# A change to a kernel

A Trainium2 kernel in raw Bass. Each change is traced through the code before it is run; then its result is given, and at the end why.

## The inputs

From the reference program:

~~~python
kernel_name = 'mk_dlrm_tower_d1_rec_r8_455df3'
~~~

The reference program's inputs, by name, type and shape:

~~~text
dense_ctx: float32 [2048, 16]
ids: int32 [2048, 27]
tbl_0: float32 [1000, 128]
tbl_1: float32 [1250, 128]
tbl_2: float32 [125000, 128]
tbl_3: float32 [1250, 128]
tbl_4: float32 [1250, 128]
tbl_5: float32 [1000, 128]
tbl_6: float32 [12500, 128]
tbl_7: float32 [12500, 128]
tbl_8: float32 [1000, 128]
tbl_9: float32 [1250, 128]
tbl_10: float32 [1250, 128]
tbl_11: float32 [12500, 128]
tbl_12: float32 [1000, 128]
tbl_13: float32 [1250, 128]
tbl_14: float32 [1000, 128]
tbl_15: float32 [1000, 128]
tbl_16: float32 [1250, 128]
tbl_17: float32 [1000, 128]
tbl_18: float32 [1250, 128]
tbl_19: float32 [12500, 128]
tbl_20: float32 [1250, 128]
tbl_21: float32 [1000, 128]
tbl_22: float32 [12500, 128]
tbl_23: float32 [12500, 128]
tbl_24: float32 [12500, 128]
tbl_25: float32 [12500, 128]
tbl_26: float32 [1250, 128]
W_top1: float32 [367, 512]
b_top1: float32 [512]
W_top2: float32 [512, 256]
b_top2: float32 [256]
W_top3: float32 [256, 1]
~~~

## The kernel

This version passes the check below.

~~~python
import concourse.bass as bass
from concourse import mybir
from contextlib import ExitStack
P = 128
BATCH = 2048
NF = 27
ST = 4
NS = BATCH // (ST * P)
TABLE_ROWS = [1000, 1250, 125000, 1250, 1250, 1000, 12500, 12500, 1000, 1250, 1250, 12500, 1000, 1250, 1000, 1000,
              1250, 1000, 1250, 12500, 1250, 1000, 12500, 12500, 12500, 12500, 1250]
HOT = [f for f in range(NF) if TABLE_ROWS[f] == 1000] + [26, 20]
HALF = 18
COLD = [f for f in range(NF) if f not in HOT and f != HALF] + [HALF]
SLOTS = COLD + HOT
NH, NC = len(HOT), len(COLD)
TABLES = HOT + [HALF]
NT = len(TABLES)
CR = 125
CHUNKS = [TABLE_ROWS[f] // CR for f in TABLES]
FROM = [sum(CHUNKS[:h]) for h in range(NT + 1)]
NCH = FROM[NH]
NX = CHUNKS[NH]
CH = max(CHUNKS)
KINDS = sorted(set(CHUNKS))
CR0 = 112
NDIST = (NF - 1) // 2
JC = 9
KC = NF // JC
KP = JC * NDIST
ND = 16
D0 = P - KP
D1 = ND - D0
KROWS = [P, KP + D1 + 1, KP]
H1, H2 = 512, 256
M1, M2 = H1 // P, H2 // P
SC = P // 2
WN = 2 * NF
SG = 32
BS = 8
NB_DOT = SG // BS
RP = NF - 1
SR = NF * RP + 1 + NDIST
TG = 4
NG = -(-NC // TG)
BACK = 3
NGX = (NC - 1) // TG
PART_ROWS = [TG * BACK, NC - 1 - TG * BACK]
ROWS_IN = [0, 1, 2, 0]
NI = 4
NO = 4
NB = 4
PLACE = [h % NB for h in range(NH)] + [3]
BEFORE = [max([g for g in range(h) if PLACE[g] == PLACE[h]], default=-1) for h in range(NT)]
LAG1 = 2
LAG2 = 3
STORED = 16 * (4 + 2)
assert ST == 4 and LAG1 < LAG2 < ST and NCH % NO == 0 and NH % 2 == 0 and NX == 10 and NGX == BACK + 1 == NG - 1
def pair_rows():
    rows = []
    for j in range(NF):
        for d in range(1, NDIST + 1):
            if j + d < NF:
                of = j, j + d
            elif j < NF - 1:
                of = j + 1, j + d - RP
            else:
                of = 0, NDIST + d
            a, b = SLOTS[of[0]], SLOTS[of[1]]
            hi, lo = max(a, b), min(a, b)
            rows.append(hi * (hi - 1) // 2 + lo)
    return rows
def dlrm_tower(nc, x):
    fp32, f32r, i32 = mybir.dt.float32, mybir.dt.float32r, mybir.dt.int32
    ALU = mybir.AluOpType
    ACT = mybir.ActivationFunctionType
    with ExitStack() as ctx:
        def sb(name, shape, dt=fp32):
            return ctx.enter_context(nc.sbuf_tensor(name, shape, dt))
        def ps(name, shape):
            return ctx.enter_context(nc.psum_tensor(name, shape, fp32))
        def sem(name):
            return ctx.enter_context(nc.semaphore(name))
        eT = sb("eT", [P, 2, P // 2, NF + NH, 2])
        table_hi = sb("table_hi", [CR, FROM[NT], P], f32r)
        table_lo = sb("table_lo", [CR, FROM[NT], P], f32r)
        rows = [sb(f"rows{i}", [P, NC, P]) for i in range(max(ROWS_IN) + 1)]
        hot_ids = [sb(f"hot_ids{i}", [P, ST * P], i32) for i in range(NI)]
        half_ids = sb("half_ids", [P, ST * P], i32)
        onehot = sb("onehot", [CR, NO, ST * P], f32r)
        row_number = sb("row_number", [P, len(KINDS), CH])
        cold_ids = sb("cold_ids", [P, NS * ST, NC], i32)
        ident = sb("ident", [P, P])
        dots = [sb(f"dots{i}", [P, WN, SG]) for i in range(2)]
        zT = [sb(f"zT{i}", [P, KC, P]) for i in range(2)]
        w1 = sb("w1", [P, KC, H1])
        w2 = sb("w2", [P, M1, H2])
        w3 = sb("w3", [P, M2])
        b2 = sb("b2", [P, M2])
        h1 = sb("h1", [P, M1, P])
        h2 = sb("h2", [P, M2, P])
        results = sb("results", [1, 2, P])
        y = [results[:, i, :] for i in range(2)]
        places = [dots[0][0:CR, :, :].rearrange("p i g -> p (i g)"), dots[1][0:CR, :, :].rearrange("p i g -> p (i g)"),
                  w2[0:CR, :, :].rearrange("p c n -> p (c n)"), w1[0:CR, :, :].rearrange("p c n -> p (c n)")]
        staging = [places[PLACE[h]][:, 0:CHUNKS[h] * P].rearrange("p (c d) -> p c d", d=P) for h in range(NT)]
        scratch = [nc.dram_tensor(f"dots_scratch{i}", (SR, P), fp32, kind="Internal").ap() for i in range(2)]
        ps_hot = [ps(f"ps_hot{i}", [P, ST * P]) for i in range(2)]
        ps_tr = [ps(f"ps_tr{i}", [P, TG, P]) for i in range(2)]
        ps_dot = [ps(f"ps_dot{i}", [P, ST * P]) for i in range(2)]
        ps_h1 = ps("ps_h1", [P, M1, P])
        ps_h2 = ps("ps_h2", [P, 4, P])
        last_h1 = [ps_hot[0][:, 0:P], ps_hot[1][:, 0:P], ps_tr[0][:, 0, :], ps_tr[1][:, 0, :]]
        last_h2 = [ps_dot[0][:, 0:P], ps_h1[:, 0, :]]
        banks = [ps_hot[0], ps_hot[1], ps_dot[0], ps_dot[1]]
        cold_ids_ready = [sem(f"cold_ids_ready{part}") for part in range(2)]
        hot_ids_ready = [sem(f"hot_ids_ready{i}") for i in range(NI)]
        raw_ready = [sem(f"raw_ready{h}") for h in range(NT)]
        first_ready = [sem(f"first_ready{part}") for part in range(2)]
        w1_ready = sem("w1_ready")
        w2_ready = sem("w2_ready")
        w3_ready = sem("w3_ready")
        b2_ready = sem("b2_ready")
        dense_ready = [sem(f"dense_ready{i}") for i in range(2)]
        row_number_ready = sem("row_number_ready")
        ident_zero = sem("ident_zero")
        ident_ready = sem("ident_ready")
        cleared = sem("cleared")
        hi_ready = sem("hi_ready")
        lo_ready = sem("lo_ready")
        onehot_ready = sem("onehot_ready")
        onehot_used = sem("onehot_used")
        half_ids_ready = sem("half_ids_ready")
        half_onehot_ready = sem("half_onehot_ready")
        half_onehot_used = sem("half_onehot_used")
        half_read = sem("half_read")
        hot_read = [sem(f"hot_read{i}") for i in range(2)]
        rows_ready = [[sem(f"rows_ready{t}_{part}") for part in range(2)] for t in range(ST)]
        transposed = [sem(f"transposed{t}") for t in range(ST)]
        tr_read = [sem(f"tr_read{i}") for i in range(2)]
        dot_done = sem("dot_done")
        dot_read = [sem(f"dot_read{i}") for i in range(2)]
        dots_stored = [sem(f"dots_stored{i}") for i in range(2)]
        z_ready = [sem(f"z_ready{i}") for i in range(2)]
        l1_done = sem("l1_done")
        h1_ready = sem("h1_ready")
        l2_done = sem("l2_done")
        h2_ready = sem("h2_ready")
        l3_done = sem("l3_done")
        l1_part_done = sem("l1_part_done")
        h1_part_ready = [sem(f"h1_part_ready{i}") for i in range(2)]
        l2_part_done = sem("l2_part_done")
        h2_part_ready = sem("h2_part_ready")
        y_ready = sem("y_ready")
        y_stored = [sem(f"y_stored{i}") for i in range(2)]
        z_last = [sem(f"z_last{c}") for c in range(KC)]
        sync_waited = sem("sync_waited")
        block = ctx.enter_context(nc.Block())
        def tile(n, t):
            return ST * n + t
        def uses(n, t):
            return (ST // 2) * n + t // 2
        def column0(t):
            return NH * (t // 2)
        def bank_reads(n, t, k):
            return 2 * tile(n, t) + k // 2
        def copy_products(copy, i, k):
            of = banks[k][:, 0:BS * WN].rearrange("p (g w) -> p w g", w=WN)
            return copy(dots[i][:, :, BS * k:BS * k + BS], of)
        def landed(n, part, final):
            return 16 * (PART_ROWS[part] * (n + 1) + (final and part == 1))
        def groups(final):
            return NG if final else NGX
        def tr_pair(t, g, final):
            return (groups(final) * t + g) % 2
        def bank_uses(n, t, g, final):
            return (NGX * ST // 2) * n + (groups(final) * t + g) // 2
        def banks_through(n, t, pair, final):
            return (NGX * ST // 2) * n + (groups(final) * (t + 1) + 1 - pair) // 2
        def hot_uses(n, h):
            return (NH // 2) * n + h // 2
        def ids_uses(n, h):
            return len(range(h % NI, NH, NI)) * n + h // NI
        def chunks(h):
            return range(FROM[h], FROM[h + 1])
        def parts(h):
            return 2 if h == 0 else 1
        def part_of(h, part):
            size = CHUNKS[h] // parts(h)
            return size * part, size * (part + 1)
        def splits(h, part=1):
            return part + 1 if h == 0 else h + 2
        def in_table(table, h, part):
            a, b = part_of(h, part)
            return table[:, FROM[h] + a:FROM[h] + b]
        def halves(n, c):
            return NX * (2 * n + c)
        def behind(n, t, lag):
            return (n, t - lag) if t >= lag else (n - 1, ST + t - lag)
        LAST = [(NS - 1, t) for t in range(ST)]
        def group(g):
            return range(TG * g, min(TG * g + TG, NC))
        def load_table(engine, h, part=0):
            a, b = part_of(h, part)
            of = x["hot"][h].rearrange("(p c) d -> p c d", p=CR)
            for at in (slice(0, CR0), slice(CR0, CR)):
                engine.dma_start(staging[h][at, a:b], of[at, a:b])\
                      .then_inc(raw_ready[h] if h else first_ready[part], 16)
        def store_dots(engine, i, groups):
            for s in groups:
                c, b = s // 2, s % 2
                at = SC * c + b
                to = scratch[i][1:1 + NF * RP, SG * s:SG * s + SG].rearrange("(j i) g -> j i g", i=RP)
                engine.dma_start(to, dots[i][at:at + WN - 1:2, NF * b + 1:NF * b + NF, :]).then_inc(dots_stored[i], 16)
        def store_first(engine, i, b):
            to = scratch[i][1 + NF * RP:SR, :].rearrange("i (c b g) -> c b i g", b=2, g=SG)[:, b]
            engine.dma_start(to, dots[i][b:b + SC + 1:SC, NF * b + NF - NDIST:NF * b + NF, :])\
                  .then_inc(dots_stored[i], 16)
        def load_pairs(engine, i, c, signal):
            pairs = bass.AP(scratch[i].tensor, (JC * c * (RP + 1) + 1) * P, [[(RP + 1) * P, JC], [P, NDIST], [1, P]])
            engine.dma_start(zT[i][0:KP, c, :], pairs).then_inc(signal, 16)
        @block.sync
        def _(sp):
            def wait(signal, count):
                sp.wait_ge(signal, count)
                sp.sem_inc(sync_waited, 1)
            def load_hot_ids(n, h):
                ids = x["hot_ids"][h:h + 1, bass.ds(n * (ST * P), ST * P)].rearrange("a s -> (a s)")
                sp.dma_start(hot_ids[h % NI][:, :], ids.partition_broadcast(P))\
                  .then_inc(hot_ids_ready[h % NI], 16)
            def load_half_ids(n):
                ids = x["hot_ids"][NH:NH + 1, bass.ds(n * (ST * P), ST * P)].rearrange("a s -> (a s)")
                sp.dma_start(half_ids[:, :], ids.partition_broadcast(P)).then_inc(half_ids_ready, 16)
            def load_weights():
                sp.wait_ge(lo_ready, splits(NH))
                at = 0
                for c in range(KC):
                    k = KROWS[c] - (c == 1)
                    sp.dma_start(w1[0:k, c, :], x["w1"][at:at + k, :]).then_inc(w1_ready, 16)
                    at += k
                bias_row = w1[KROWS[1] - 1:KROWS[1], 1, :]
                sp.dma_start(bias_row, x["b1"].rearrange("(a n) -> a n", a=1)).then_inc(w1_ready, 16)
                with nc.allow_non_contiguous_dma(reason="256 weights onto the partitions, once"):
                    sp.dma_start(w3[:, :], x["w3"].rearrange("(m p) o -> p (m o)", p=P)).then_inc(w3_ready, 16)
                    sp.dma_start(b2[:, :], x["b2"].rearrange("(m p) -> p m", p=P)).then_inc(b2_ready, 16)
                sp.dma_start(w2[:, :, :], x["w2"].rearrange("(c p) n -> p c n", p=P)).then_inc(w2_ready, 16)
                sp.wait_ge(cleared, 2)
            def supertile(n, first=False, final=False):
                for h in range(NI, NH):
                    if first:
                        sp.wait_ge(lo_ready, splits(BEFORE[h]))
                        load_table(sp, h)
                    wait(onehot_ready, NCH * n + FROM[h - NI + 1])
                    load_hot_ids(n, h)
                if first:
                    sp.wait_ge(lo_ready, splits(BEFORE[NH]))
                    load_table(sp, NH)
                    load_weights()
                if not final:
                    wait(onehot_ready, NCH * (n + 1))
                for t in range(ST):
                    i = t % 2
                    end = final and t == ST - 1
                    samples = bass.ds(tile(n, t) * P, P)
                    wait(z_ready[i], 16 * KC * uses(n, t))
                    wait(dot_read[0], 2 * tile(n, t) + 2)
                    wait(dot_read[1], 2 * tile(n, t) + 2)
                    store_dots(sp, i, range(2) if end else range(4))
                    for b in range(1 if end else 2):
                        store_first(sp, i, b)
                    if not (first and t == 0):
                        wait(l1_done, tile(n, t) - 1)
                    sp.dma_start(zT[i][KP:P, 0, :], x["dense"][0:D0, samples]).then_inc(dense_ready[i], 16)
                    sp.dma_start(zT[i][KP:KP + D1, 1, :], x["dense"][D0:ND, samples]).then_inc(dense_ready[i], 16)
                    if not final:
                        load_hot_ids(n + 1, t)
                    if not final and t == 2:
                        wait(half_onehot_ready, halves(n, 2))
                        load_half_ids(n + 1)
                    wait(dots_stored[i], STORED * (uses(n, t) + 1))
                    for c in range(KC):
                        if not end:
                            load_pairs(sp, i, c, z_ready[i])
                        elif c != 1:
                            load_pairs(sp, i, c, z_last[c])
            sp.dma_start(cold_ids[:, 0:ST, :], x["cold_ids"][:, 0:ST, :]).then_inc(cold_ids_ready[0], 16)
            load_hot_ids(0, 0)
            load_table(sp, 0, 1)
            load_hot_ids(0, 1)
            load_table(sp, 2)
            load_hot_ids(0, 2)
            load_hot_ids(0, 3)
            load_half_ids(0)
            sp.dma_start(cold_ids[:, ST:, :], x["cold_ids"][:, ST:, :]).then_inc(cold_ids_ready[1], 16)
            supertile(0, first=True)
            with sp.Fori(1, NS - 1) as n:
                supertile(n)
            supertile(NS - 1, final=True)
            for i in range(2):
                sp.wait_ge(y_stored[i], 16 * (ST // 2) * NS)
                sp.wait_ge(dots_stored[i], STORED * (ST // 2) * NS)
        @block.gpsimd
        def _(pool):
            pool.iota(row_number[:, 0, :], pattern=[[1, CH]], base=0, channel_multiplier=KINDS[0],
                      allow_small_or_imprecise_dtypes=True).then_inc(row_number_ready, 1)
            pool.iota(row_number[:, 1, :], pattern=[[1, CH]], base=0, channel_multiplier=KINDS[1],
                      allow_small_or_imprecise_dtypes=True).then_inc(row_number_ready, 1)
            pool.memset(ident[:, :], 0.0).then_inc(ident_zero, 1)
            pool.wait_ge(ident_zero, 1)
            pool.affine_select(out=ident[:, :], in_=ident[:, :], compare_op=ALU.not_equal, fill=1.0, base=0,
                               pattern=[[-1, P]], channel_multiplier=1).then_inc(ident_ready, 1)
            for k in range(NS * ST):
                n, t = k // ST, k % ST
                if k in (0, ST):
                    pool.wait_ge(cold_ids_ready[k // ST], 16)
                final = n == NS - 1
                n0, t0 = max([(m, u) for m in range(NS) for u in range(ST) if ROWS_IN[u] == ROWS_IN[t] and (m, u) < (n, t)],
                             default=(-1, 0))
                for f in range(NC if final else NC - 1):
                    g = f // TG
                    if f % TG == 0 and n0 >= 0 and g < groups(n0 == NS - 1):
                        pool.wait_ge(transposed[t0], NGX * n0 + g + 1)
                    pool.indirect_dma_start(
                        out=rows[ROWS_IN[t]][:, f, :], out_offset=None, in_=x["cold"][f][:, :],
                        in_offset=bass.IndirectOffsetOnAxis(ap=cold_ids[:, k, f:f + 1], axis=0),
                    ).then_inc(rows_ready[t][g // BACK], 16)
        @block.vector
        def _(dve):
            def split_low(h, part=0):
                a, b = part_of(h, part)
                dve.wait_ge(hi_ready, splits(h, part))
                dve.tensor_tensor(in_table(table_lo, h, part), staging[h][:, a:b], in_table(table_hi, h, part),
                                  ALU.subtract).then_inc(lo_ready, 1)
            def half_onehots(n, c, pairs):
                dve.wait_ge(half_ids_ready, 16 * (n + 1))
                for j in pairs:
                    if c == 0 and j < NO:
                        dve.wait_ge(onehot_used, NCH * n + NCH - NO + j + 1)
                    elif j >= NO:
                        dve.wait_ge(half_onehot_used, halves(n, c) + 2 * (j - NO + 1))
                    elif j == 0:
                        dve.wait_ge(half_onehot_used, halves(n, c))
                    for b in range(2):
                        k = 2 * j + b
                        row = row_number[0:CR, KINDS.index(CHUNKS[NH]), k:k + 1]
                        dve.tensor_scalar(onehot[:, j % NO, 2 * P * b:2 * P * b + 2 * P],
                                          half_ids[0:CR, 2 * P * c:2 * P * c + 2 * P], row, None, ALU.is_equal)\
                           .then_inc(half_onehot_ready, 1)
            def supertile(n, first=False, final=False):
                if not first:
                    dve.wait_ge(half_onehot_used, halves(n, 0))
                for h in range(NH):
                    if first:
                        split_low(h)
                    dve.wait_ge(hot_ids_ready[h % NI], 16 * (ids_uses(n, h) + 1))
                    for c in chunks(h):
                        if first and h == 0 and c == part_of(0, 1)[0]:
                            split_low(0, 1)
                        if not (first and c < NO):
                            dve.wait_ge(onehot_used, NCH * n + c - NO + 1)
                        k = c - FROM[h]
                        row = row_number[0:CR, KINDS.index(CHUNKS[h]), k:k + 1]
                        dve.tensor_scalar(onehot[:, c % NO, :], hot_ids[h % NI][0:CR, :], row, None,
                                          ALU.is_equal).then_inc(onehot_ready, 1)
                if first:
                    split_low(NH)
                if not final:
                    half_onehots(n, 0, range(NX // 2))
                for t in range(ST):
                    i = t % 2
                    for g in range(groups(final)):
                        if tr_pair(t, g, final) == 1:
                            f = group(g)
                            dve.wait_ge(transposed[t], NGX * n + g + 1)
                            if not (first and t == 0):
                                dve.wait_ge(dot_done, NB_DOT * (tile(n, t) - 1))
                            at = column0(t) + f[0]
                            dve.tensor_copy(eT[:, i, :, at:at + len(f), :],
                                            ps_tr[1][:, 0:len(f), :].rearrange("d f (q b) -> d q f b", b=2))\
                               .then_inc(tr_read[1], 1)
                    if not final and t == 1:
                        half_onehots(n, 1, range(NO))
                    dve.wait_ge(dots_stored[i], STORED * uses(n, t))
                    for k in (0, 2):
                        dve.wait_ge(dot_done, NB_DOT * tile(n, t) + k + 1)
                        copy_products(dve.tensor_copy, i, k).then_inc(dot_read[0], 1)
                    if not final and t == 1:
                        half_onehots(n, 1, range(NO, NX // 2))
            for i in range(2):
                dve.memset(zT[i][96:P, 1, :], 1.0).then_inc(cleared, 1)
            for i in range(2):
                dve.memset(ps_dot[i][:, :], 0.0).then_inc(cleared, 1)
            dve.wait_ge(row_number_ready, 2)
            supertile(0, first=True)
            with dve.Fori(1, NS - 1) as n:
                supertile(n)
            supertile(NS - 1, final=True)
            for m in range(2, M1):
                dve.wait_ge(l1_part_done, m + 1)
                dve.tensor_scalar(h1[:, m, :], last_h1[m], 0.0, None, ALU.max).then_inc(h1_part_ready[1], 1)
        @block.scalar
        def _(act):
            def split_high(h, part=0):
                a, b = part_of(h, part)
                act.wait_ge(raw_ready[h] if h else first_ready[part], 32)
                act.copy(in_table(table_hi, h, part), staging[h][:, a:b]).then_inc(hi_ready, 1)
            def half_out(n, c):
                act.wait_ge(half_onehot_used, halves(n, c) + NX)
                if c:
                    act.wait_ge(dot_done, NB_DOT * (tile(n, 1) + 1))
                at = column0(2 * c) + NC - 1
                act.copy(eT[:, :, :, at, :], ps_hot[0][:, 0:2 * P].rearrange("d (i q b) -> d i q b", i=2, b=2))\
                   .then_inc(half_read, 1)
            def hidden1(n, t):
                act.wait_ge(l1_done, tile(n, t) + 1)
                act.activation(h1[:, :, :], ps_h1[:, :, :], ACT.Relu).then_inc(h1_ready, 1)
            def hidden2(n, t):
                act.wait_ge(l2_done, tile(n, t) + 1)
                for m in range(M2):
                    act.activation(h2[:, m, :], ps_h2[:, m, :], ACT.Relu, bias=b2[:, m:m + 1]).then_inc(h2_ready, 1)
            def output(n, t, ending=False):
                act.wait_ge(l3_done, tile(n, t) + 1)
                if ending:
                    act.wait_ge(y_stored[t % 2], 16 * uses(n, t))
                elif not (isinstance(n, int) and tile(n, t) == 0):
                    before = behind(n, t, 1)
                    act.wait_ge(y_stored[before[1] % 2], 16 * (uses(*before) + 1))
                act.copy(y[t % 2], ps_h2[0:1, M2, :]).then_inc(y_ready, 1)
            def store_y(n, t):
                act.wait_ge(y_ready, tile(n, t) + 1)
                act.dma_start(x["y"][bass.ds(tile(n, t) * P, P), :].rearrange("s o -> o s"), y[t % 2])\
                   .then_inc(y_stored[t % 2], 16)
            def products_out(n, t):
                i = t % 2
                act.wait_ge(dots_stored[i], STORED * uses(n, t))
                for k in (1, 3):
                    act.wait_ge(dot_done, NB_DOT * tile(n, t) + k + 1)
                    copy_products(act.copy, i, k).then_inc(dot_read[1], 1)
            def transposed_out(n, t, g, first):
                f = group(g)
                act.wait_ge(transposed[t], NGX * n + g + 1)
                if not (first and t == 0):
                    act.wait_ge(dot_done, NB_DOT * (tile(n, t) - 1))
                at = column0(t) + f[0]
                act.copy(eT[:, t % 2, :, at:at + len(f), :],
                         ps_tr[0][:, 0:len(f), :].rearrange("d f (q b) -> d q f b", b=2)).then_inc(tr_read[0], 1)
            def supertile(n, first=False, final=False):
                if not first:
                    act.wait_ge(dot_done, NB_DOT * ST * n)
                for h in range(NH):
                    act.wait_ge(onehot_used, NCH * n + FROM[h + 1])
                    act.copy(eT[:, :, :, NC + h:NC + h + NH + 1:NH, :],
                             ps_hot[h % 2][:, :].rearrange("d (a i q b) -> d i q a b", a=2, i=2, b=2))\
                       .then_inc(hot_read[h % 2], 1)
                    if first and h + NB < NH:
                        split_high(h + NB)
                    if first and h == BEFORE[NH]:
                        split_high(NH)
                if not final:
                    half_out(n, 0)
                for t in range(ST):
                    end = final and t == ST - 1
                    own = [g for g in range(groups(final)) if tr_pair(t, g, final) == 0]
                    for g in own:
                        if not (end and g >= BACK):
                            transposed_out(n, t, g, first)
                    if first and t == LAG2:
                        act.wait_ge(b2_ready, 16)
                    if not (first and t < LAG2):
                        hidden2(*behind(n, t, LAG2))
                    if not (first and t < LAG1):
                        hidden1(*behind(n, t, LAG1))
                    for g in own:
                        if end and g >= BACK:
                            transposed_out(n, t, g, first)
                    if not (first and t < LAG2):
                        output(*behind(n, t, LAG2))
                    products_out(n, t)
                    if not final and t == 1:
                        half_out(n, 1)
                    if not (first and t < LAG2):
                        store_y(*behind(n, t, LAG2))
            load_table(act, 0, 0)
            load_table(act, 1)
            load_table(act, 3)
            split_high(0, 0)
            split_high(0, 1)
            for h in range(1, NB):
                split_high(h)
            supertile(0, first=True)
            with act.Fori(1, NS - 1) as n:
                supertile(n)
            supertile(NS - 1, final=True)
            act.wait_ge(dot_read[0], 2 * ST * NS)
            act.wait_ge(dot_read[1], 2 * ST * NS)
            act.wait_ge(z_ready[1], 16 * KC * uses(*LAST[ST - 1]))
            store_dots(act, 1, range(2, 4))
            store_first(act, 1, 1)
            hidden2(*LAST[1])
            hidden1(*LAST[2])
            output(*LAST[1])
            store_y(*LAST[1])
            act.wait_ge(dots_stored[1], STORED * (uses(*LAST[3]) + 1))
            load_pairs(act, 1, 1, z_last[1])
            hidden2(*LAST[2])
            output(*LAST[2], ending=True)
            store_y(*LAST[2])
            for m in range(2):
                act.wait_ge(l1_part_done, m + 1)
                act.activation(h1[:, m, :], last_h1[m], ACT.Relu).then_inc(h1_part_ready[0], 1)
            for m in range(M2):
                act.wait_ge(l2_part_done, m + 1)
                act.activation(h2[:, m, :], last_h2[m], ACT.Relu, bias=b2[:, m:m + 1]).then_inc(h2_part_ready, 1)
            output(*LAST[3], ending=True)
            store_y(*LAST[3])
        @block.tensor
        def _(pe):
            def lookups(n, first):
                for h in range(NH):
                    if first:
                        pe.wait_ge(lo_ready, splits(h, 0))
                    pe.wait_ge(hot_read[h % 2], hot_uses(n, h))
                    if h < 2 and not first:
                        pe.wait_ge(dot_read[h], bank_reads(n, 0, h) - 1)
                    for c in chunks(h):
                        if first and h == 0 and c == part_of(0, 1)[0]:
                            pe.wait_ge(lo_ready, splits(0, 1))
                        pe.wait_ge(onehot_ready, NCH * n + c + 1)
                        pe.matmul(ps_hot[h % 2][:, :], table_hi[:, c, :], onehot[:, c % NO, :],
                                  start=(c == FROM[h]), stop=False)
                        pe.matmul(ps_hot[h % 2][:, :], table_lo[:, c, :], onehot[:, c % NO, :],
                                  start=False, stop=(c == FROM[h + 1] - 1)).then_inc(onehot_used, 1)
            def half_lookup(n, c, first):
                if c == 0:
                    pe.wait_ge(hot_read[0], hot_uses(n, NH))
                    if first:
                        pe.wait_ge(lo_ready, splits(NH))
                else:
                    pe.wait_ge(dot_read[0], 2 * tile(n, 1) + 1)
                for k in range(NX):
                    j, b = k // 2, k % 2
                    pe.wait_ge(half_onehot_ready, halves(n, c) + k + 1)
                    of = onehot[:, j % NO, 2 * P * b:2 * P * b + 2 * P]
                    pe.matmul(ps_hot[0][:, 0:2 * P], table_hi[:, FROM[NH] + k, :], of, start=(k == 0), stop=False)
                    pe.matmul(ps_hot[0][:, 0:2 * P], table_lo[:, FROM[NH] + k, :], of, start=False, stop=(k == NX - 1))\
                      .then_inc(half_onehot_used, 1)
            def transposes(n, t, g, final):
                if g in (0, BACK):
                    part = g // BACK
                    pe.wait_ge(rows_ready[t][part], landed(n, part, final))
                pair = tr_pair(t, g, final)
                pe.wait_ge(tr_read[pair], bank_uses(n, t, g, final))
                for f in group(g):
                    last = pe.transpose(ps_tr[pair][:, f - TG * g, :], rows[ROWS_IN[t]][:, f, :], ident[:, :])
                last.then_inc(transposed[t], 1)
            def products(n, t, q, first, final):
                if q == 0:
                    for pair in range(2):
                        pe.wait_ge(tr_read[pair], banks_through(n, t, pair, final))
                        pe.wait_ge(hot_read[pair], hot_uses(n + 1, pair))
                    if not final:
                        pe.wait_ge(half_read, 2 * n + t // 2 + 1)
                if first and t == 0 and q == 1:
                    pe.wait_ge(cleared, 4)
                for k in (2 * q, 2 * q + 1):
                    if not (first and t == 0):
                        pe.wait_ge(dot_read[k % 2], bank_reads(n, t, k) - 1)
                    for g in range(BS):
                        for c in range(2):
                            e = eT[:, t % 2, SG * c + BS * k + g, column0(t):column0(t) + NF, :]
                            last = pe.matmul(banks[k][SC * c:SC * c + WN, WN * g:WN * g + WN],
                                             e.rearrange("d a b -> d (a b)"), e.rearrange("d a b -> d b a"),
                                             start=True, stop=True)
                    last.then_inc(dot_done, 1)
            def layer1(n, t, m):
                i = t % 2
                if m == 0:
                    pe.wait_ge(dense_ready[i], 32 * (uses(n, t) + 1))
                    pe.wait_ge(z_ready[i], 16 * KC * (uses(n, t) + 1))
                    pe.wait_ge(h1_ready, tile(n, t))
                for c in range(KC):
                    k = KROWS[c]
                    last = pe.matmul(ps_h1[:, m, :], w1[0:k, c, m * P:(m + 1) * P], zT[i][0:k, c, :],
                                     start=(c == 0), stop=(c == KC - 1))
                if m == M1 - 1:
                    last.then_inc(l1_done, 1)
            def last_layer1():
                pe.wait_ge(dense_ready[1], 32 * (uses(*LAST[3]) + 1))
                for c in range(KC):
                    pe.wait_ge(z_last[c], 16)
                    k = KROWS[c]
                    for m in range(M1):
                        of = pe.matmul(last_h1[m], w1[0:k, c, m * P:(m + 1) * P], zT[1][0:k, c, :],
                                       start=(c == 0), stop=(c == KC - 1))
                        if c == KC - 1:
                            of.then_inc(l1_part_done, 1)
            def layer2(n, t):
                pe.wait_ge(h1_ready, tile(n, t) + 1)
                pe.wait_ge(y_ready, tile(n, t))
                for m in range(M2):
                    for c in range(M1):
                        last = pe.matmul(ps_h2[:, m, :], w2[:, c, m * P:(m + 1) * P], h1[:, c, :],
                                         start=(c == 0), stop=(c == M1 - 1))
                last.then_inc(l2_done, 1)
            def last_layer2():
                for m in range(M2):
                    for at, c in enumerate((0, 2, 1, 3)):
                        if m == 0:
                            pe.wait_ge(h1_part_ready[c // 2], c % 2 + 1)
                        of = pe.matmul(last_h2[m], w2[:, c, m * P:(m + 1) * P], h1[:, c, :],
                                       start=(at == 0), stop=(at == M1 - 1))
                    of.then_inc(l2_part_done, 1)
            def layer3(n, t, parts=False):
                if not parts:
                    pe.wait_ge(h2_ready, M2 * (tile(n, t) + 1))
                else:
                    pe.wait_ge(y_ready, tile(n, t))
                for m in range(M2):
                    if parts:
                        pe.wait_ge(h2_part_ready, m + 1)
                    last = pe.matmul(ps_h2[0:1, M2, :], w3[:, m:m + 1], h2[:, m, :],
                                     start=(m == 0), stop=(m == M2 - 1))
                last.then_inc(l3_done, 1)
            def supertile(n, first=False, final=False):
                lookups(n, first)
                if not final:
                    half_lookup(n, 0, first)
                for t in range(ST):
                    end = final and t == ST - 1
                    for g in range(groups(final)):
                        if end and g == BACK:
                            for m in range(BACK - 1, M1):
                                layer1(*behind(n, t, LAG1), m)
                            layer2(*behind(n, t, LAG2))
                        elif g and not (first and t <= LAG1 or end and g > BACK):
                            layer1(*behind(n, t, LAG1), g - 1)
                        transposes(n, t, g, final)
                    if not final and not (first and t <= LAG1):
                        layer1(*behind(n, t, LAG1), M1 - 1)
                    if not (first and t < LAG2 or end):
                        layer2(*behind(n, t, LAG2))
                    if end:
                        layer3(*behind(n, t, LAG2))
                    products(n, t, 0, first, final)
                    if first and t == LAG1:
                        pe.wait_ge(w1_ready, 16 * (KC + 1))
                        pe.wait_ge(w2_ready, 16)
                        pe.wait_ge(w3_ready, 16)
                        for m in range(M1):
                            layer1(n, 0, m)
                    if not (first and t < LAG2 or end):
                        layer3(*behind(n, t, LAG2))
                    products(n, t, 1, first, final)
                    if not final and t == 1:
                        half_lookup(n, 1, first)
            pe.wait_ge(ident_ready, 1)
            supertile(0, first=True)
            for n in range(1, NS - 1):
                supertile(n)
            supertile(NS - 1, final=True)
            layer2(*LAST[1])
            for m in range(M1):
                layer1(*LAST[2], m)
            layer3(*LAST[1])
            layer2(*LAST[2])
            layer3(*LAST[2])
            last_layer1()
            last_layer2()
            layer3(*LAST[3], parts=True)
def kernel(**inputs):
    import numpy as np
    import concourse.bacc as bacc
    from concourse.bass_utils import run_bass_kernel_spmd
    nc = bacc.Bacc("TRN2", target_bir_lowering=False, num_devices=1)
    ids = np.asarray(inputs["ids"]).reshape(NS * ST, 2, 2, SG, NF).transpose(0, 1, 3, 2, 4).reshape(BATCH, NF)
    w1 = np.ascontiguousarray(inputs["W_top1"])
    npairs = NF * NDIST
    order = pair_rows()
    w1_rows = (order[0:KP] + list(range(npairs, npairs + D0)) + order[KP:2 * KP]
               + list(range(npairs + D0, npairs + ND)) + order[2 * KP:])
    arrays = {
        "cold_ids": np.ascontiguousarray(ids[:, COLD].reshape(NS * ST, P, NC).transpose(1, 0, 2)),
        "hot_ids": np.ascontiguousarray(ids[:, TABLES].T),
        "dense": np.ascontiguousarray(np.asarray(inputs["dense_ctx"]).T),
        "w1": np.ascontiguousarray(w1[w1_rows]),
        "b1": np.ascontiguousarray(inputs["b_top1"]),
        "w2": np.ascontiguousarray(inputs["W_top2"]),
        "b2": np.ascontiguousarray(inputs["b_top2"]),
        "w3": np.ascontiguousarray(inputs["W_top3"]),
    }
    for f in range(NF):
        arrays[f"tbl_{f}"] = np.ascontiguousarray(inputs[f"tbl_{f}"])
    x = {name: nc.dram_tensor(f"in_{name}", a.shape, mybir.dt.from_np(a.dtype), kind="ExternalInput").ap()
         for name, a in arrays.items()}
    x["cold"] = [x[f"tbl_{f}"] for f in COLD]
    x["hot"] = [x[f"tbl_{f}"] for f in TABLES]
    x["y"] = nc.dram_tensor("out_y", (BATCH, 1), mybir.dt.float32, kind="ExternalOutput").ap()
    dlrm_tower(nc, x)
    r = run_bass_kernel_spmd(nc, [{f"in_{name}": a for name, a in arrays.items()}], core_ids=[0])
    return r.results[0]["out_y"]
~~~

## The check

Each version is built for the chip and then run in the instruction-level simulator with its race detector on. The run must end, and the outputs must be finite and agree with the reference within bounds. A version can fail by a data race, a semaphore race, a deadlock, NaN or inf, wrong values, a read of memory that it has not written, or a refusal by the build. The simulator fills memory that was never written with NaN and refuses most reads of bytes that still belong to an earlier tile. The race detector takes semaphore waits and drains, with what follows from them, as order. Queue order serves between TensorE's matmuls and transposes, except in the row-tile case below; on another engine it does not order a compute instruction's write after an earlier compute instruction's read, whatever the distance. It also counts as data races, when nothing orders them, two engines on one PSUM bank and 32-partition quadrant, reads included; two matmuls from different row tiles of one tiling mode into one bank and quadrant; and two Pool instructions in which different Q7 cores both read or both write the same 16 partitions, the cores being counted from each operand's start partition. A wait on an engine's compute instruction covers its earlier compute instructions. Most reads of SBUF or PSUM bytes last written under another tensor's name are refused, padding included.

## Change 1, to the kernel above

~~~diff
--- before.py
+++ after.py
@@ -105,10 +105,13 @@
         staging = [places[PLACE[h]][:, 0:CHUNKS[h] * P].rearrange("p (c d) -> p c d", d=P) for h in range(NT)]
         scratch = [nc.dram_tensor(f"dots_scratch{i}", (SR, P), fp32, kind="Internal").ap() for i in range(2)]
         ps_hot = [ps(f"ps_hot{i}", [P, ST * P]) for i in range(2)]
-        ps_tr = [ps(f"ps_tr{i}", [P, TG, P]) for i in range(2)]
-        ps_dot = [ps(f"ps_dot{i}", [P, ST * P]) for i in range(2)]
-        ps_h1 = ps("ps_h1", [P, M1, P])
-        ps_h2 = ps("ps_h2", [P, 4, P])
+        ps_tr_h1 = ps("ps_tr_h1", [P, 3, 4, P])
+        ps_dot_h2 = ps("ps_dot_h2", [P, 3, 4, P])
+        apart = [bank.rearrange("p a c d -> p (a c) d")[0:CR] for bank in (ps_tr_h1, ps_dot_h2)]
+        ps_tr = [ps_tr_h1[:, i] for i in range(2)]
+        ps_dot = [ps_dot_h2[:, i].rearrange("p c d -> p (c d)") for i in range(2)]
+        ps_h1 = ps_tr_h1[:, 2]
+        ps_h2 = ps_dot_h2[:, 2]
         last_h1 = [ps_hot[0][:, 0:P], ps_hot[1][:, 0:P], ps_tr[0][:, 0, :], ps_tr[1][:, 0, :]]
         last_h2 = [ps_dot[0][:, 0:P], ps_h1[:, 0, :]]
         banks = [ps_hot[0], ps_hot[1], ps_dot[0], ps_dot[1]]
@@ -164,8 +167,8 @@
         def bank_reads(n, t, k):
             return 2 * tile(n, t) + k // 2
         def copy_products(copy, i, k):
-            of = banks[k][:, 0:BS * WN].rearrange("p (g w) -> p w g", w=WN)
-            return copy(dots[i][:, :, BS * k:BS * k + BS], of)
+            of = banks[k][0:SC + WN, 0:BS * WN].rearrange("p (g w) -> p w g", w=WN)
+            return copy(dots[i][0:SC + WN, :, BS * k:BS * k + BS], of)
         def landed(n, part, final):
             return 16 * (PART_ROWS[part] * (n + 1) + (final and part == 1))
         def groups(final):
@@ -328,7 +331,8 @@
             def split_low(h, part=0):
                 a, b = part_of(h, part)
                 dve.wait_ge(hi_ready, splits(h, part))
-                dve.tensor_tensor(in_table(table_lo, h, part), staging[h][:, a:b], in_table(table_hi, h, part),
+                high = apart[h % 2][:, 0:CHUNKS[h]] if h else in_table(table_hi, h, part)
+                dve.tensor_tensor(in_table(table_lo, h, part), staging[h][:, a:b], high,
                                   ALU.subtract).then_inc(lo_ready, 1)
             def half_onehots(n, c, pairs):
                 dve.wait_ge(half_ids_ready, 16 * (n + 1))
@@ -387,8 +391,6 @@
                         half_onehots(n, 1, range(NO, NX // 2))
             for i in range(2):
                 dve.memset(zT[i][96:P, 1, :], 1.0).then_inc(cleared, 1)
-            for i in range(2):
-                dve.memset(ps_dot[i][:, :], 0.0).then_inc(cleared, 1)
             dve.wait_ge(row_number_ready, 2)
             supertile(0, first=True)
             with dve.Fori(1, NS - 1) as n:
@@ -402,7 +404,12 @@
             def split_high(h, part=0):
                 a, b = part_of(h, part)
                 act.wait_ge(raw_ready[h] if h else first_ready[part], 32)
-                act.copy(in_table(table_hi, h, part), staging[h][:, a:b]).then_inc(hi_ready, 1)
+                high = act.copy(in_table(table_hi, h, part), staging[h][:, a:b])
+                if h:
+                    if h > 2:
+                        act.wait_ge(lo_ready, splits(h - 2))
+                    high = act.copy(apart[h % 2][:, 0:CHUNKS[h]].bitcast(f32r), staging[h])
+                high.then_inc(hi_ready, 1)
             def half_out(n, c):
                 act.wait_ge(half_onehot_used, halves(n, c) + NX)
                 if c:
@@ -559,8 +566,6 @@
                         pe.wait_ge(hot_read[pair], hot_uses(n + 1, pair))
                     if not final:
                         pe.wait_ge(half_read, 2 * n + t // 2 + 1)
-                if first and t == 0 and q == 1:
-                    pe.wait_ge(cleared, 4)
                 for k in (2 * q, 2 * q + 1):
                     if not (first and t == 0):
                         pe.wait_ge(dot_read[k % 2], bank_reads(n, t, k) - 1)
~~~

### Trace

1. Hunks in order.
 - PSUM: `ps_tr`, `ps_h1` become views of `ps_tr_h1` [128,3,4,128]. `ps_dot`, `ps_h2` become views of `ps_dot_h2`. `apart` holds [125,12,128] views of both.
 - `copy_products` covers partitions 0:118 instead of 0:128.
 - `split_low(h)` for h≥1 takes its high part from `apart[h % 2]`.
 - The two memsets of `ps_dot` go, and `cleared` ends at 2.
 - `split_high(h)` for h≥1 makes a second copy, into PSUM; for h>2 a wait on `lo_ready` stands between the copies. `hi_ready` moves to the second copy.
 - PE loses `wait_ge(cleared, 4)`.

2. Space and shape. Each big tensor has 3·4·128·4 = 6144 B per partition, which is three 2 KiB banks. With `ps_hot` that makes 2+3+3 = 8 banks, the whole 16 KiB. Declaration order places them at banks 0, 1, 2–4 and 5–7, so every view at `[:, i]` is exactly one bank. Each matmul output stays within one bank. `ps_tr[i]` is [128,4,128], `ps_dot[i]` is [128,512], and `ps_h1`/`ps_h2` are [128,4,128]: the same shapes as before, so `last_h1`, `last_h2` and `banks` index alike.

3. Sizes of the splits. HOT is eight tables of 1000 rows, then 26 and 20, so NH=10 and NT=11. CHUNKS is 8 for h=0..7 and 10 for h=8,9,10. The view `apart[h % 2][:, 0:CHUNKS[h]]` needs at most 10 of 12 chunks. `staging[h]` is [125,CHUNKS,128], which matches.

4. Operand rules. The ACT copy writes a 4-byte dtype (f32r) to PSUM from SBUF, at most 1280 elements. The Trainium skill's PSUM page allows ScalarE writes of 4-byte dtypes. It also says a VectorE instruction may take at most one tensor input from PSUM; `split_low` has staging in SBUF and `high` in PSUM, one each. A single access spanning three banks: the Trainium skill's advanced-details page grants multi-bank reads on trn2, while for a multi-bank ScalarE write it does not say. No printed line forbids it.

5. Values. Does `table_lo` still equal staging minus the rounded high? The second copy goes to `apart[...].bitcast(f32r)`, with the same source and output dtype as the copy into `table_hi`, so the rounding is the same. DVE reads those bits as fp32. The low part is unchanged. For h=0 `table_hi` is still read directly.

6. First write and read of `apart`. h=1 uses `ps_dot_h2`, h=2 uses `ps_tr_h1`, h=3 uses `ps_dot_h2` again. DVE waits `hi_ready >= splits(h)`: 3 for h=1, which comes after parts 0, 1 and the PSUM copy of h=1. The increment is on the second ACT copy, and a wait on it covers the earlier copy to `table_hi`. PE then sees `table_hi` through `lo_ready`, as its matmuls require.

7. Overwrite of `apart`. Can ACT write h=3 while DVE reads h=1? `act.wait_ge(lo_ready, splits(h - 2))` asks 3, i.e. split_low of 0a, 0b and 1. For h=10 it asks splits(8)=10. So reads precede the rewrite, and the earlier ACT write is ordered through DVE. While ACT writes h, DVE may read h-1, but that is in the other tensor: banks 2–4 against 5–7.

8. Does the new wait deadlock? Before `supertile`, ACT stops at h=3 for `lo_ready` 3. DVE reaches split_low(1) after the onehots of h=0; those need `onehot_used` up to 4. PE's lookup of h=0 needs `hot_read[0] >= 0` and lo_ready 1 and 2, with no help from ACT beyond the two parts. split_low(1) needs hi_ready 3, already given. ACT resumes.

9. In the loop at ACT's h, `split_high(h + 4)` needs lo of h+2. That needs DVE past the onehots of h+1, hence PE in lookup h+1, hence `hot_read[(h+1)%2] >= (h+1)//2`. The last of these comes from ACT's copy at h-1. It also needs hi of h+2, given at ACT's h-2 or in the prologue. Trip h=0: lo_ready 4, split_low(2) needs hi 4, given. Middle h=3: split_high(7) needs lo of 5, with hi of 5 given at h=1; PE at h=4 needs hot_read[0] ≥ 2, given by h=0,2. Trip h=5: split_high(9) needs lo of 7, hi given at h=3.

10. Last split: BEFORE[10]=7, so at h=7 ACT waits raw_ready[10], then lo_ready 10. SP loads table 10 after lo_ready ≥ splits(7)=9, and ACT's own copy of hot 7 is already past. lo of 8 needs PE in h=7, which needs hot_read[1] ≥ 3 from h=1,3,5: given. SP's loads of ids 4..9 wait on `BEFORE[h]`=h-4 and on older onehots, behind all this. No cycle.

11. Staging reuse. The second copy reads `staging[h]` as well; the next DMA into that place waits lo_ready of the old table, which follows hi_ready. `load_weights` waits for 12. Closed.

12. The removed wait `cleared, 4`. Besides the memsets, what orders PE's first writes to banks 2–7 after ACT and DVE? `half_lookup(0, 0, first)` runs before any transpose or product and does `pe.wait_ge(lo_ready, splits(NH))`, value 12. Increments total 2+10 = 12, so every PSUM split read is over, and through hi_ready every ACT write too. SP still waits `cleared` for 2, which the two zT memsets supply.

13. Unwritten PSUM rows. `copy_products` reads partitions 0:118, while the matmuls write 0:54 and 64:118. Who writes 54:64 of `ps_dot` now? h=1,3,5,7 write eight chunks = `a` 0 and 1 in full, partitions 0:125, under the name `ps_dot_h2`. The read covers columns 0:432 of 512. These are finite table values under the same tensor name. In `ps_hot` the lookups wrote all 128 partitions. The final reads of these rows reach `dots`, but stores take rows up to 64+53=117 with parity steps inside 0:54 and 64:118; `store_first` takes b and b+64. Garbage rows are never stored, and rows 118:128 are no longer needed.

14. Order of that read. DVE and ACT read the ACT-written rows after `dot_done`, which PE raises after lo_ready 12, itself after hi_ready. The ordering closes for DVE. Engine pairs per bank in the steady state are those of the old separate tensors, with the same waits.

15. Zero regions: every group begins with `start=True` within its own bank, so joining tensors changes no has_written behaviour.

16. Weighing: no fault was found. The riskiest new access is ACT's PSUM copy over DVE's earlier read, closed by `act.wait_ge(lo_ready, splits(h - 2))`. Next come rows 54:64 of `ps_dot`, closed by the odd splits. What remains is builder acceptance of a three-bank tensor and the bitcast output. The forecast is a pass.

Verdict before the run: it passes the check (chance of passing: 87 in 100).

### Result

The version passed the check. It also gave the right result on a Trainium2 chip.

## Why change 1 passed

A near version read memory that it had not written, or went out of bounds:

~~~text
RuntimeError: Attempt to read data for psum tensor ps_dot_h2 (id: 4) accessed memory that's partially uninitialized
~~~

From that version to this one:

~~~diff
--- before.py
+++ after.py
@@ -168,6 +168,6 @@
             return 2 * tile(n, t) + k // 2
         def copy_products(copy, i, k):
-            of = banks[k][:, 0:BS * WN].rearrange("p (g w) -> p w g", w=WN)
-            return copy(dots[i][:, :, BS * k:BS * k + BS], of)
+            of = banks[k][0:SC + WN, 0:BS * WN].rearrange("p (g w) -> p w g", w=WN)
+            return copy(dots[i][0:SC + WN, :, BS * k:BS * k + BS], of)
         def landed(n, part, final):
             return 16 * (PART_ROWS[part] * (n + 1) + (final and part == 1))
~~~

The place most easily broken is what `copy_products` reads from `ps_dot` once its memsets are gone. The product matmuls write partitions `SC * c:SC * c + WN`, that is 0:54 and 64:118. Rows 54:64 lie inside the read but no product writes them. They are filled by the second copy in `split_high`: for h = 1, 3, 5, 7, 9 it goes to `ps_dot_h2`, and at least eight chunks of 128 words cover both `ps_dot` banks on partitions 0:125.

Nothing writes partitions 125:128 of those banks before `copy_products` reads them; only `last_layer2`, after the last of these reads, writes all 128 partitions, and only in `ps_dot[0][:, 0:P]`. The near version reads `banks[k][:, 0:BS * WN]`, all 128 partitions, and the message names `ps_dot_h2` as "partially uninitialized". It names no rows, but by the code they are likely 125, 126 and 127. The passing version reads `[0:SC + WN, 0:BS * WN]`, 118 partitions, which for `k` = 2 and 3 are all written under the name `ps_dot_h2`. Before the change, `dve.memset(ps_dot[i][:, :], 0.0)` covered all 128.

Stores reach at most row 117 and skip 54:64, so the leftover table values never enter the output.

The deciding rule, that every byte a ScalarE or VectorE copy reads must have been written, comes from the stated check and the message. The near version on a chip: not run.

The trace in hindsight. The forecast was right. Step 13 decided it: it set the new 0:118 read against writes of 0:54, 64:118 and 0:125, and followed the stores up to row 117. It did not spell out that 125:128 stay unwritten, though its numbers give that. Steps 7 to 10 recount correctly: `splits(1)` is 3, `splits(8)` is 10, `BEFORE[NH]` is 7, and the ten tables besides the first contribute ten of the twelve increments. Step 4 had left a ScalarE write over three banks open and step 16 the builder's view of the joined tensor and the bitcast output; the simulator pass settles builder acceptance, and the correct chip run supports both on hardware.

To carry over. When a clearing memset of a PSUM buffer is removed, compare the partitions of every later read with those that the remaining writers cover, gaps between matmul outputs and the rows past a 125-partition copy included.
